# A change to a kernel

A Trainium2 kernel in raw Bass. Each change is traced through the code before it is run; then its result is given, and at the end why.

## The inputs

From the reference program:

~~~python
kernel_name = 'mk_adj_preln_d2_adj_r2_d7995d'
_drawn_inputs = setup_inputs
def setup_inputs(seed: int=0):
    np.random.seed(seed)
    _w = jnp.asarray
    def _rec_inputs():
        import jax
        import jax.numpy as jnp
        _gk = jax.random.key(seed)
        x = -0.0005207 + 1.001 * jax.random.normal(jax.random.fold_in(_gk, 1), (4096, 256), jnp.float32)
        _w = (1.0 + jnp.arange(4096, dtype=jnp.float32)) ** (-0.5)
        _w = _w / _w.mean()
        _pij = jnp.clip(0.00195312 * _w[:, None] * _w[None, :], 0.0, 1.0)
        _a = jax.random.uniform(jax.random.fold_in(_gk, 2), (4096, 4096)) < _pij
        _af = _a.astype(jnp.float32)
        adj = _af
        return (x, adj)
    x, adj = _rec_inputs()
    def _L0_gnn_setup():
        import jax, jax.numpy as jnp
        import numpy as np
        ALPHA = 0.2
        NEG_INF = -1000000000000.0
        key = jax.random.key(seed)
        k1, k2, k3, k4, k5 = jax.random.split(key, 5)
        N, F = (2048, 256)
        inp = jax.random.normal(k1, (N, F), dtype=jnp.float32)
        adj = jax.random.randint(k2, (N, N), 0, 2).astype(jnp.float32)
        W = jax.random.normal(k3, (F, F), dtype=jnp.float32) * (1.414 / np.sqrt(F))
        a = jax.random.normal(k4, (2 * F, 1), dtype=jnp.float32) * 0.05
        wtrans = jax.random.normal(k5, (2 * F, F), dtype=jnp.float32) * (1.414 / np.sqrt(1.5 * F))
        return {'inp': inp, 'adj': adj, 'W': W, 'a': a, 'wtrans': wtrans}
    _L0_gnn_all = _L0_gnn_setup()
    _L0_gnn_in = {k: v for k, v in _L0_gnn_all.items() if k in ('W', 'a', 'wtrans')}
    del _L0_gnn_all
    def _L1_gnn_setup():
        import jax, jax.numpy as jnp
        import numpy as np
        N = 4096
        D = 256
        L = 2
        NEG_SLOPE = 0.01
        def _gat_layer(x, W, adj):
            proj = x @ W
            Wh, Ws = jnp.split(proj, 2, axis=-1)
            scores = Wh @ Ws.T
            a = jax.nn.softmax(scores, axis=-1) * adj
            out = a @ Wh
            out = out + x
            return jax.nn.leaky_relu(out, NEG_SLOPE)
        key = jax.random.key(seed)
        k1, k2, k3 = jax.random.split(key, 3)
        inputs = jax.random.normal(k1, (N, D), dtype=jnp.float32)
        adj = jax.random.randint(k2, (N, N), 0, 2).astype(jnp.float32)
        W_stack = jax.random.normal(k3, (L, D, 2 * D), dtype=jnp.float32) * (1.0 / np.sqrt(D))
        return {'inputs': inputs, 'adj': adj, 'W_stack': W_stack}
    _L1_gnn_all = _L1_gnn_setup()
    _L1_gnn_in = {k: v for k, v in _L1_gnn_all.items() if k in ('W_stack',)}
    del _L1_gnn_all
    return {'x': x, 'adj': adj, 'L0_gnn_W': _L0_gnn_in['W'], 'L0_gnn_a': _L0_gnn_in['a'], 'L0_gnn_wtrans': _L0_gnn_in['wtrans'], 'L1_gnn_W_stack': _L1_gnn_in['W_stack']}
def setup_inputs(seed=0):
    import zlib
    import numpy as np
    out = dict(_drawn_inputs(seed))
    spreads = {}
    factors = {'L1_gnn_W_stack': 4.747}
    for name, (base, spread) in spreads.items():
        noise = np.random.default_rng([zlib.crc32(name.encode()), seed]).standard_normal(out[name].shape)
        drawn = base * np.exp(spread * noise) if base else spread * noise
        out[name] = jnp.asarray(drawn.astype(out[name].dtype))
    for name, factor in factors.items():
        out[name] = (out[name] * factor).astype(out[name].dtype)
    return out
~~~

## The kernel

This version passes the check below. Parts that the changes do not touch are left out, as marked.

~~~python
from contextlib import ExitStack
import concourse.bass as bass
from concourse import mybir
F32 = mybir.dt.float32
F32R = mybir.dt.float32r
ALU = mybir.AluOpType
ACT = mybir.ActivationFunctionType
AX = mybir.AxisListType.X
P = 128
BANK = 512
EPS = 1e-5
SLOPE_0 = 0.2
SLOPE_1 = 0.01
PENALTY = -1e30
LOWEST = -3e38
class Memory:
    def __init__(self, nc, ctx, phase):
        self.nc, self.ctx, self.phase = nc, ctx, phase
    def sbuf(self, name, shape, dtype=F32):
        return self.ctx.enter_context(self.nc.sbuf_tensor(f"{self.phase}_{name}", shape, dtype))
    def psum(self, name, shape):
        return self.ctx.enter_context(self.nc.psum_tensor(f"{self.phase}_{name}", shape, F32))
    def sem(self, name):
        return self.ctx.enter_context(self.nc.semaphore(f"{self.phase}_{name}"))
def wait(eng, sem, count):
    if not isinstance(count, int) or count > 0:
        eng.wait_ge(sem, count)
def in_register(eng, count):
    return count if isinstance(count, int) else eng.to_reg(count)
def pairs_of_tiles(eng, tiles, peel_last, step):
# ... lines 31 to 35 left out
    for t in range(tiles - peel_last, tiles):
        step(t, t % 2, t)
def identity_matrix(pool, ident, zeroed, made):
    pool.memset(ident[:], 0.0).then_inc(zeroed, 1)
    pool.wait_ge(zeroed, 1)
    pool.affine_select(out=ident[:], in_=ident[:], compare_op=ALU.not_equal, fill=1.0, base=0,
                       pattern=[[-1, P]], channel_multiplier=1).then_inc(made, 1)
def three_products(pe, out, lhs, rhs, first, last):
    (lhs_hi, lhs_lo), (rhs_hi, rhs_lo) = lhs, rhs
    pe.matmul(out, lhs_hi, rhs_hi, start=first, stop=False)
    pe.matmul(out, lhs_hi, rhs_lo, start=False, stop=False)
    return pe.matmul(out, lhs_lo, rhs_hi, start=False, stop=last)
class LayerNorm:
    def __init__(self, mem, tiles, width):
# ... lines 50 to 61 left out
        self.normed = mem.sem("normed")
    def statistics(self, dve, row, t):
        dve.bn_stats(self.stats[:, bass.ds(t, 1), :].rearrange("p a s -> p (a s)"), row).then_inc(self.stats_ready, 1)
    def join(self, dve, part, k):
        s, mean, var, diff = self.stats, self.mean[:, part], self.var[:, part], self.diff[:, part]
        dve.wait_ge(self.stats_ready, part.stop)
        dve.tensor_tensor(mean, s[:, part, 1], s[:, part, 4], ALU.add).then_inc(self.join_step, 1)
        dve.tensor_tensor(diff, s[:, part, 1], s[:, part, 4], ALU.subtract).then_inc(self.join_step, 1)
        dve.tensor_tensor(var, s[:, part, 2], s[:, part, 5], ALU.add).then_inc(self.join_step, 1)
        dve.wait_ge(self.join_step, 6 * k + 3)
        dve.tensor_scalar(mean, mean, 0.5, None, ALU.mult).then_inc(self.join_step, 1)
        dve.tensor_tensor(diff, diff, diff, ALU.mult).then_inc(self.join_step, 1)
        dve.tensor_scalar(var, var, 1.0 / self.width, EPS, ALU.mult, ALU.add).then_inc(self.join_step, 1)
        dve.wait_ge(self.join_step, 6 * k + 6)
        dve.scalar_tensor_tensor(out=var, in0=diff, scalar=0.25, in1=var, op0=ALU.mult,
                                 op1=ALU.add).then_inc(self.variance_ready, 1)
    def deviation(self, act, part, k):
        act.wait_ge(self.variance_ready, k + 1)
        act.activation(self.var[:, part], self.var[:, part], ACT.Sqrt).then_inc(self.deviation_ready, 1)
    def affine(self, dve, part, k):
        dve.wait_ge(self.deviation_ready, k + 1)
        dve.reciprocal(self.scale[:, part], self.var[:, part]).then_inc(self.affine_step, 1)
        dve.wait_ge(self.affine_step, 2 * k + 1)
        dve.scalar_tensor_tensor(out=self.shift[:, part], in0=self.mean[:, part], scalar=-1.0,
                                 in1=self.scale[:, part], op0=ALU.mult, op1=ALU.mult).then_inc(self.affine_step, 1)
    def apply(self, act, row, t):
        act.activation(row, row, ACT.Relu, bias=self.shift[:, bass.ds(t, 1)],
                       scale=self.scale[:, bass.ds(t, 1)]).then_inc(self.normed, 1)
def first_block(nc, x, adj, W, a, wtrans, x1_dram, x1_norm):
    N, D = x.shape
    T = N // P
    KT = D // P
    PIECE = 1024
    PIECES = N // PIECE
    GROUPS = N // BANK
    TURNS = BANK // P
    RING = 4
    with ExitStack() as ctx:
        keep = Memory(nc, ctx, "l0")
        h_hi = keep.sbuf("h_hi", [P, T, D], F32R)
        h_lo = keep.sbuf("h_lo", [P, T, D], F32R)
        r_row = keep.sbuf("r_row", [P, N])
        r_row_low = keep.sbuf("r_row_low", [P, N])
        s_high = keep.sbuf("s_high", [P, T])
        ident = keep.sbuf("ident", [P, P])
        wt_hi = keep.sbuf("wt_hi", [P, 2 * KT, D], F32R)
        wt_lo = keep.sbuf("wt_lo", [P, 2 * KT, D], F32R)
        with ExitStack() as inner:
            mem = Memory(nc, inner, "l0a")
            norm = LayerNorm(mem, T, D)
            rows = mem.sbuf("rows", [P, T, D])
            w_in = mem.sbuf("w_in", [P, KT, D])
            w_turned = mem.sbuf("w_turned", [P, KT, D])
            a_in = mem.sbuf("a_in", [P, 2 * KT])
            a_wide = mem.sbuf("a_wide", [P, 2 * KT, P])
            u_row = mem.sbuf("u_row", [P, 2, D])
            ones = mem.sbuf("ones", [P, P])
            wt_in = mem.sbuf("wt_in", [P, 2 * KT, D])
            junk = mem.sbuf("junk", [P, 2, D])
            r_col = mem.sbuf("r_col", [P, T])
            diag = mem.sbuf("diag", [P, 2, TURNS, P])
            turned = mem.psum("turned", [P, KT, D])
            u_psum = mem.psum("u_psum", [P, 2, D])
            r_psum = mem.psum("r_psum", [P, 2, BANK])
            PARTS = 4
            parts = [slice(k * T // PARTS, (k + 1) * T // PARTS) for k in range(PARTS)]
            rows_in = [mem.sem(f"rows_in{k}") for k in range(PARTS)]
            weights_in = mem.sem("weights_in")
            zeroed = mem.sem("zeroed")
            ident_made = mem.sem("ident_made")
            ones_made = mem.sem("ones_made")
            w_turns = mem.sem("w_turns")
            w_copied = mem.sem("w_copied")
            a_spread = mem.sem("a_spread")
            u_ready = mem.sem("u_ready")
            u_copied = mem.sem("u_copied")
            dots_done = mem.sem("dots_done")
            h_hi_made = mem.sem("h_hi_made")
            diag_made = mem.sem("diag_made")
            r_ready = mem.sem("r_ready")
            r_copied = mem.sem("r_copied")
            r_low_copied = mem.sem("r_low_copied")
            wt_hi_made = mem.sem("wt_hi_made")
            with nc.Block() as block:
                @block.sync
                def _(sp):
                    tiled = x.rearrange("(t p) d -> p t d", p=P)
                    for k, part in enumerate(parts):
                        sp.dma_start(rows[:, part, :], tiled[:, part, :]).then_inc(rows_in[k], 16)
                @block.gpsimd
                def _(pool):
                    pool.memset(ones[:], 1.0).then_inc(ones_made, 1)
                    identity_matrix(pool, ident, zeroed, ident_made)
                    pool.wait_ge(weights_in, 48)
                    pool.tensor_copy(wt_hi[:], wt_in[:]).then_inc(wt_hi_made, 1)
                    pool.wait_ge(wt_hi_made, 1)
                    pool.tensor_tensor(wt_lo[:], wt_in[:], wt_hi[:].bitcast(F32), ALU.subtract)
                    for k, part in enumerate(parts):
                        pool.wait_ge(h_hi_made, k + 1)
                        pool.tensor_tensor(h_lo[:, part, :], rows[:, part, :], h_hi[:, part, :].bitcast(F32),
                                           ALU.subtract)
                @block.scalar
                def _(act):
                    act.dma_start(w_in[:], W.rearrange("(k p) n -> p k n", p=P)).then_inc(weights_in, 16)
                    act.dma_start(a_in[:], a.rearrange("(k p) o -> p (k o)", p=P),
                                  allow_slow_non_contiguous=True).then_inc(weights_in, 16)
                    act.dma_start(wt_in[:], wtrans.rearrange("(k p) n -> p k n", p=P)).then_inc(weights_in, 16)
                    def norm_part(k):
                        norm.deviation(act, parts[k], k)
                        act.wait_ge(norm.affine_step, 2 * k + 2)
                        with act.Fori(parts[k].start, parts[k].stop) as t:
                            norm.apply(act, rows[:, bass.ds(t, 1), :].rearrange("p a d -> p (a d)"), t)
                        act.wait_ge(norm.normed, parts[k].stop)
                        act.copy(h_hi[:, parts[k], :], rows[:, parts[k], :]).then_inc(h_hi_made, 1)
                    def diagonals(g):
                        act.wait_ge(dots_done, 2 * TURNS * (g + 1))
                        wait(act, r_ready, g - 1)
                        for k in range(TURNS):
                            act.mul(diag[:, g % 2, k, :], ident[:], r_col[:, g * TURNS + k:g * TURNS + k + 1]
                                    ).then_inc(diag_made, 1)
                    def spread(g):
                        act.wait_ge(r_ready, g + 1)
                        act.copy(r_row[:, g * BANK:(g + 1) * BANK], r_psum[:, g % 2, :]).then_inc(r_copied, 1)
                    act.wait_ge(ident_made, 1)
                    per_part = GROUPS // PARTS
                    for k in range(PARTS + 2):
                        if k < PARTS:
                            norm_part(k)
                        if k >= 2:
                            for g in range((k - 2) * per_part, (k - 1) * per_part):
                                diagonals(g)
                                if g >= 1:
                                    spread(g - 1)
                    spread(GROUPS - 1)
                @block.vector
                def _(dve):
                    dve.wait_ge(weights_in, 48)
                    dve.wait_ge(ones_made, 1)
                    for k in range(2 * KT):
                        dve.tensor_scalar(a_wide[:, k, :], ones[:], a_in[:, k:k + 1],
                                          1.0 - SLOPE_0 if k < KT else 1.0, ALU.mult, ALU.mult
                                          ).then_inc(a_spread, 1)
                    dve.wait_ge(w_turns, 1)
                    dve.tensor_copy(w_turned[:], turned[:]).then_inc(w_copied, 1)
                    def dots(t):
                        row = rows[:, bass.ds(t, 1), :].rearrange("p a d -> p (a d)")
                        dve.wait_ge(norm.normed, t + 1)
                        wait(dve, dots_done, 2 * t)
                        for k, col in ((0, s_high), (1, r_col)):
                            dve.scalar_tensor_tensor(
                                out=junk[:, k, :], in0=row, scalar=1.0, in1=u_row[:, k, :], op0=ALU.mult,
                                op1=ALU.mult, accum_out=col[:, bass.ds(t, 1)]).then_inc(dots_done, 1)
                    def low_row(g):
                        cols = slice(g * BANK, (g + 1) * BANK)
                        dve.wait_ge(r_copied, g + 1)
                        dve.tensor_scalar(r_row_low[:, cols], r_row[:, cols], SLOPE_0, None, ALU.mult)
                    per_part = GROUPS // PARTS
                    for k in range(PARTS + 2):
                        if k < PARTS:
                            dve.wait_ge(rows_in[k], 16)
                            with dve.Fori(parts[k].start, parts[k].stop) as t:
                                norm.statistics(dve, rows[:, bass.ds(t, 1), :].rearrange("p a d -> p (a d)"), t)
                            norm.join(dve, parts[k], k)
                        if 1 <= k <= PARTS:
                            norm.affine(dve, parts[k - 1], k - 1)
                        if k == 1:
                            dve.wait_ge(u_ready, 1)
                            dve.tensor_copy(u_row[:], u_psum[:]).then_inc(u_copied, 1)
                            dve.wait_ge(u_copied, 1)
                        if k >= 2:
                            first = parts[k - 2].start
                            if first == 0:
                                dots(0)
                            with dve.Fori(max(first, 1), parts[k - 2].stop) as t:
                                dots(t)
                    for g in range(GROUPS):
                        low_row(g)
                @block.tensor
                def _(pe):
                    pe.wait_ge(ident_made, 1)
                    pe.wait_ge(weights_in, 48)
                    for k in range(KT):
                        for m in range(KT):
                            last = pe.transpose(turned[:, m, k * P:(k + 1) * P], w_in[:, k, m * P:(m + 1) * P],
                                                ident[:])
                    last.then_inc(w_turns, 1)
                    pe.wait_ge(w_copied, 1)
                    pe.wait_ge(a_spread, 2 * KT)
                    for half in range(2):
                        for k in range(KT):
                            last = pe.matmul(u_psum[:, half, :], a_wide[:, half * KT + k, :], w_turned[:, k, :],
                                             start=(k == 0), stop=(k == KT - 1))
                    last.then_inc(u_ready, 1)
                    for g in range(GROUPS):
                        pe.wait_ge(diag_made, TURNS * (g + 1))
                        wait(pe, r_copied, g - 1)
                        pe.matmul(r_psum[:, g % 2, :], ones[:], diag[:, g % 2, :, :].rearrange("p k n -> p (k n)"),
                                  start=True, stop=True).then_inc(r_ready, 1)
        with ExitStack() as inner:
            mem = Memory(nc, inner, "l0b")
            adj_pieces = mem.sbuf("adj_pieces", [P, PIECES, PIECE])
            score = mem.sbuf("score", [P, PIECE])
            pos = mem.sbuf("pos", [P, N])
            neg = mem.sbuf("neg", [P, 2, N])
# ... lines 266 to 279 left out
            acc = mem.psum("acc", [P, 2, BANK])
            means_psum = mem.psum("means_psum", [P, BANK])
            new_psum = mem.psum("new_psum", [P, BANK])
            adj_in = [mem.sem(f"adj_in{q}") for q in range(PIECES)]
            penalty_ready = mem.sem("penalty_ready")
            score_ready = mem.sem("score_ready")
            pos_masked = mem.sem("pos_masked")
            neg_masked = mem.sem("neg_masked")
# ... lines 288 to 307 left out
            LAG = 3
            G2 = 2 * GROUPS
            with nc.Block() as block:
                @block.sync
                def _(sp):
                    def load(t, q, free):
                        if free is not None:
                            wait(sp, neg_masked, free)
                        sp.dma_start(adj_pieces[:, q, :], adj[bass.ds(t * P, P), q * PIECE:(q + 1) * PIECE]
                                     ).then_inc(adj_in[q], 16)
                    for q in range(PIECES):
                        load(0, q, None)
                    for q in range(PIECES):
                        load(1, q, q + 1)
                    def step(t, u, known):
                        if known is None or known < T - 2:
                            for q in range(PIECES):
                                load(t + 2, q, PIECES * (t + 1) + q + 1)
                        wait(sp, x1_ready, t)
                        sp.dma_start(x_in[:], x[bass.ds(t * P, P), :]).then_inc(x_in_sem, 16)
                        if known != 0:
                            store(t - 1, 1 - u)
                    def store(t, u):
                        sp.dma_start(x1_dram[bass.ds(t * P, P), :], x1[:, u, :]).then_inc(x1_out[u], 16)
                    pairs_of_tiles(sp, T, 2, step)
                    sp.wait_ge(x1_ready, T)
                    store(T - 1, (T - 1) % 2)
                    for u in range(2):
                        sp.wait_ge(x1_out[u], 16 * (T // 2))
                @block.gpsimd
                def _(pool):
                    with pool.Fori(16, 16 * T + 16, 16) as arrived:
                        for q in range(PIECES):
                            pool.wait_ge(adj_in[q], 16)
                            pool.wait_ge(adj_in[q], arrived)
                            pool.tensor_scalar(adj_pieces[:, q, :], adj_pieces[:, q, :], 0.0, PENALTY,
                                               ALU.is_le, ALU.mult).then_inc(penalty_ready, 1)
                @block.scalar
                def _(act):
                    def exponential(t, q, sign, u):
# ... lines 348 to 351 left out
                        act.activation(piece, piece, ACT.Exp, bias=neg_max[:, u, sign:sign + 1],
                                       accum_out=sum_parts[:, u, sign, q:q + 1]).then_inc(done, 1)
                    def split(t, s):
                        n = G2 * t + s
                        act.wait_ge(turns, n + 1)
                        wait(act, products, n - RING + 1)
                        act.copy(turned_hi[:, s % RING, :], turn_psum[:, s % RING, :]).then_inc(hi_ready, 1)
                    def mean_rows(t, sign):
                        act.wait_ge(inverse_ready, t + 1)
                        wait(act, means_turned, t)
                        act.wait_ge(products, G2 * t + GROUPS * (sign + 1))
                        act.mul(means[:, sign, :], acc[:, sign, 0:D], inverse[:, sign:sign + 1]
                                ).then_inc(means_ready, 1)
                    def means_high(t):
                        act.wait_ge(means_turned, t + 1)
                        act.copy(means_hi[:], means_psum[:]).then_inc(means_hi_ready, 1)
                    def exp_low(t):
                        act.wait_ge(new_ready, t + 1)
                        wait(act, elu_ready, t)
                        act.activation(low[:], new_psum[:, 0:D], ACT.Relu, scale=-1.0).then_inc(low_ready, 1)
                        act.wait_ge(low_ready, t + 1)
# ... lines 373 to 398 left out
                def _(dve):
                    def masked(t, k, u, known_prep=None):
                        q, kind = divmod(k, 3)
                        cols = slice(q * PIECE, (q + 1) * PIECE)
                        if kind == 0:
                            if q == 0:
                                wait(dve, neg_max_ready, t)
                            wait(dve, turns, G2 * (t - 1) + 2 * q + 2)
                            dve.wait_ge(penalty_ready, PIECES * t + q + 1)
                            wait(dve, neg_masked, PIECES * t + q)
                            dve.scalar_tensor_tensor(
                                out=score[:], in0=r_row[:, cols], scalar=s_high[:, bass.ds(t, 1)],
                                in1=r_row_low[:, cols], op0=ALU.add, op1=ALU.max).then_inc(score_ready, 1)
                        elif kind == 1:
                            dve.wait_ge(score_ready, 1)
# ... lines 414 to 417 left out
                        else:
                            dve.tensor_tensor_reduce(neg[:, u, cols], adj_pieces[:, q, :], score[:], 1.0, LOWEST,
                                                     ALU.subtract, ALU.max, max_parts[:, 1, q:q + 1]
                                                     ).then_inc(neg_masked, 1)
                    def maxima(t, u):
                        dve.wait_ge(neg_masked, PIECES * (t + 1))
                        dve.tensor_reduce(neg_max[:, u, :], max_parts[:], AX, ALU.max, negate=True
                                          ).then_inc(neg_max_ready, 1)
# ... lines 426 to 431 left out
                    def totals(t, u):
                        dve.wait_ge(pos_exp, PIECES * (t + 1))
                        dve.wait_ge(neg_exp, PIECES * (t + 1))
                        wait(dve, means_ready, 2 * t)
                        for sign in range(2):
                            dve.tensor_reduce(total[:, sign:sign + 1], sum_parts[:, u, sign, :], AX, ALU.add,
# ... lines 438 to 444 left out
                    def finish_elu(t, u):
# ... lines 446 to 448 left out
                        dve.scalar_tensor_tensor(out=x1[:, u, :], in0=new_psum[:, 0:D], scalar=0.0, in1=low[:],
                                                 op0=ALU.max, op1=ALU.add).then_inc(elu_ready, 1)
                        dve.wait_ge(elu_ready, t + 1)
                        dve.wait_ge(x_in_sem, 16 * t + 16)
# ... lines 453 to 477 left out
                def _(pe):
                    def turn(t, s, u):
                        n = G2 * t + s
                        sign, g = divmod(s, GROUPS)
                        rows, done = ((pos, pos_exp), (neg[:, u, :], neg_exp))[sign]
                        pe.wait_ge(done, PIECES * t + g * BANK // PIECE + 1)
                        wait(pe, lo_ready, n - RING + 1)
                        for k in range(TURNS):
                            col = g * BANK + k * P
                            last = pe.transpose(turn_psum[:, s % RING, k * P:(k + 1) * P], rows[:, col:col + P],
                                                ident[:])
                        last.then_inc(turns, 1)
                    def weigh(t, s):
                        n = G2 * t + s
                        sign, g = divmod(s, GROUPS)
                        pe.wait_ge(hi_ready, n + 1)
                        pe.wait_ge(lo_ready, n + 1)
                        if g == 0:
                            wait(pe, means_ready, 2 * (t - 1) + sign + 1)
                        for k in range(TURNS):
                            j = g * TURNS + k
                            cols = slice(k * P, (k + 1) * P)
                            last = three_products(
                                pe, acc[:, sign, 0:D],
                                (turned_hi[:, s % RING, cols], turned_lo[:, s % RING, cols]),
                                (h_hi[:, j, :], h_lo[:, j, :]), j == 0, j == T - 1)
                        last.then_inc(products, 1)
                    def turn_means(t):
                        pe.wait_ge(means_ready, 2 * t + 2)
                        wait(pe, means_lo_ready, t)
                        for k in range(2 * KT):
                            last = pe.transpose(means_psum[:, k * P:(k + 1) * P],
                                                means[:, k // KT, (k % KT) * P:(k % KT + 1) * P], ident[:])
                        last.then_inc(means_turned, 1)
                    def project_means(t):
                        pe.wait_ge(means_lo_ready, t + 1)
                        wait(pe, elu_ready, t)
                        for k in range(2 * KT):
                            cols = slice(k * P, (k + 1) * P)
                            last = three_products(pe, new_psum[:, 0:D], (means_hi[:, cols], means_lo[:, cols]),
                                                  (wt_hi[:, k, :], wt_lo[:, k, :]), k == 0, k == 2 * KT - 1)
                        last.then_inc(new_ready, 1)
                    def step(t, u, known):
                        for s in range(G2):
                            turn(t, s, u)
                            if s >= LAG:
                                weigh(t, s - LAG)
                            elif known != 0:
                                weigh(t - 1, G2 - LAG + s)
                            if known != 0:
                                if s == 5:
                                    turn_means(t - 1)
                                if s == 7:
                                    project_means(t - 1)
                    pairs_of_tiles(pe, T, 2, step)
                    for s in range(G2 - LAG, G2):
                        weigh(T - 1, s)
                    turn_means(T - 1)
                    project_means(T - 1)
def attention_layer(nc, name, v, norm, W, adj, wh_dram, residual, result):
    N, D = v.shape
    T = N // P
    KT = D // P
    PIECE = 1024
    PIECES = N // PIECE
    GROUPS = N // BANK
    TURNS = BANK // P
    RING = 4
    SCORE_BANKS = 4
    TURN_BANKS = 2
    QUADS = T // TURNS
    with ExitStack() as ctx:
        keep = Memory(nc, ctx, name)
        ident = keep.sbuf("ident", [P, P])
# ... lines 552 to 555 left out
        with ExitStack() as inner:
# ... lines 557 to 564 left out
            OUTS = 2 * KT + TURNS * D // BANK
# ... lines 566 to 568 left out
            ident_made = mem.sem("ident_made")
            w_in_sem = mem.sem("w_in_sem")
# ... lines 571 to 606 left out
            def ring(o, u):
                return (OUTS * u + o) % RING
            with nc.Block() as block:
                @block.sync
                def _(sp):
                    sp.dma_start(w_in[:], W.rearrange("(k p) n -> p k n", p=P)).then_inc(w_in_sem, 16)
                    def load(c, u):
                        turned, stored = in_register(sp, c - 1), in_register(sp, 8 * (c - u))
                        wait(sp, v_turned, turned)
                        if norm is not None:
                            wait(sp, v_out[u], stored)
                        sp.dma_start(rows[:, u, :, :], by_tile[:, bass.ds(c * TURNS, TURNS), :]
                                     ).then_inc(rows_in[u], 16)
                        if norm is not None and not (isinstance(c, int) and c == 0):
                            store_rows(c - 1, 1 - u)
                    def store_rows(c, u):
                        sp.wait_ge(norm[1].normed, TURNS * (c + 1))
                        sp.dma_start(v_by_tile[:, bass.ds(c * TURNS, TURNS), :], rows[:, u, :, :]
                                     ).then_inc(v_out[u], 16)
                    def nothing(c, u):
                        pass
                    slots(sp, load, nothing)
                    if norm is not None:
                        store_rows(QUADS - 1, 1)
                        for u in range(2):
                            sp.wait_ge(v_out[u], 8 * QUADS)
                @block.gpsimd
                def _(pool):
                    identity_matrix(pool, ident, zeroed, ident_made)
                    def store_wh(c, u):
                        pool.wait_ge(out_lo_made, OUTS * c + KT)
                        for k in range(TURNS):
                            pool.dma_start(
                                wh_dram[bass.ds((c * TURNS + k) * P, P), :].rearrange("p (h n) -> p h n", n=P),
                                stage[:, u, :, :, k * P:(k + 1) * P].rearrange("p h k n -> p (h k) n")
                            ).then_inc(stage_out[u], 16)
                    def nothing(c, u):
                        pass
                    slots(pool, nothing, store_wh)
                    for u in range(2):
                        pool.wait_ge(stage_out[u], 16 * TURNS * QUADS // 2)
                @block.scalar
                def _(act):
                    if norm is not None:
                        norm[1].deviation(act, slice(0, T), 0)
                        act.wait_ge(norm[1].affine_step, 2)
                    def normalise(c, u):
                        if norm is not None:
                            act.wait_ge(rows_in[u], 8 * (c - u) + 16)
                            for k in range(TURNS):
                                norm[1].apply(act, rows[:, u, k, :], c * TURNS + k)
                    def turned_parts(c, u):
                        if isinstance(c, int) and c == 0:
                            normalise(0, 0)
                        act.wait_ge(v_turned, c + 1)
                        wait(act, out_ready, OUTS * (c - 1))
                        act.copy(vt_hi[:, u, :, :], vt_psum[:, u, :, :]).then_inc(vt_hi_made, 1)
                        if not (isinstance(c, int) and c == QUADS - 1):
                            normalise(c + 1, 1 - u)
                    def high_parts(c, u):
                        for o in range(OUTS):
                            act.wait_ge(out_ready, OUTS * c + o + 1)
                            if o == 0 and (not isinstance(c, int) or c > 1):
                                act.wait_ge(stage_out[u], 8 * TURNS * (c - u))
                            act.copy(split_to(o, c, u, True), out_psum[:, ring(o, u), :]).then_inc(out_hi_made, 1)
                    slots(act, turned_parts, high_parts)
                @block.vector
                def _(dve):
                    if norm is not None:
                        norm[1].join(dve, slice(0, T), 0)
                    dve.wait_ge(w_in_sem, 16)
                    dve.tensor_copy(w_hi[:], w_in[:]).then_inc(w_hi_made, 1)
                    dve.wait_ge(w_hi_made, 1)
                    if norm is not None:
                        norm[1].affine(dve, slice(0, T), 0)
                    dve.tensor_tensor(w_lo[:], w_in[:], w_hi[:].bitcast(F32), ALU.subtract).then_inc(w_lo_made, 1)
                    def turned_parts(c, u):
                        dve.wait_ge(vt_hi_made, c + 1)
                        dve.tensor_tensor(vt_lo[:, u, :, :], vt_psum[:, u, :, :], vt_hi[:, u, :, :].bitcast(F32),
                                          ALU.subtract).then_inc(vt_lo_made, 1)
                    def low_parts(c, u):
                        for o in range(OUTS):
                            dve.wait_ge(out_hi_made, OUTS * c + o + 1)
                            dve.tensor_tensor(split_to(o, c, u, False), out_psum[:, ring(o, u), :],
                                              split_to(o, c, u, True).bitcast(F32), ALU.subtract
                                              ).then_inc(out_lo_made, 1)
                    slots(dve, turned_parts, low_parts)
# ... lines 694 to 731 left out
        with ExitStack() as inner:
# ... lines 733 to 767 left out
            LOADS = 32 if residual is not None else 16
# ... lines 769 to 808 left out
                def _(act):
                    def exponential(t, q, u):
                        if q == 0:
                            act.wait_ge(neg_max_ready, t + 1)
                        piece = rows[:, u, q * PIECE:(q + 1) * PIECE]
                        act.activation(piece, piece, ACT.Exp, bias=neg_max[:, u:u + 1],
                                       accum_out=sum_parts[:, u, q:q + 1]).then_inc(exp_ready, 1)
                    def split(t, g):
                        n = GROUPS * t + g
                        act.wait_ge(turns, n + 1)
                        wait(act, products, n - RING + 1)
                        act.copy(turned_hi[:, g % RING, :], turn_psum[:, g % TURN_BANKS, :]).then_inc(hi_ready, 1)
                    for q in range(PIECES):
                        exponential(0, q, 0)
                    def step(t, u, known):
                        for g in range(GROUPS):
                            split(t, g)
                            if g < PIECES and known != T - 1:
                                exponential(t + 1, g, 1 - u)
                    pairs_of_tiles(act, T, 2, step)
# ... lines 829 to 942 left out
def build(nc, x, adj, W, a, wtrans, w_stack, out):
    N, D = x.shape
    x1 = nc.dram_tensor("x1_rows", (N, D), F32, kind="Internal").ap()
    h2 = nc.dram_tensor("h2_rows", (N, D), F32, kind="Internal").ap()
    v1 = nc.dram_tensor("v1_rows", (N, D), F32, kind="Internal").ap()
    wh = nc.dram_tensor("wh_tiles", (N, 2 * D), F32, kind="Internal").ap()
# ... lines 949 to 953 left out
_INS = ["x", "adj", "L0_gnn_W", "L0_gnn_a", "L0_gnn_wtrans", "L1_gnn_W_stack"]
def kernel(**inputs):
# ... lines 956 to 961 left out
    for name in _INS:
        arr = _np.ascontiguousarray(inputs[name])
        arrays[f"in_{name}_dram"] = arr
        args.append(nc.dram_tensor(f"in_{name}_dram", arr.shape, _mybir.dt.from_np(arr.dtype),
                                   kind="ExternalInput").ap())
    shape = inputs["x"].shape
    args.append(nc.dram_tensor("out_0_dram", shape, _mybir.dt.float32, kind="ExternalOutput").ap())
# ... lines 969 to 972 left out
~~~

## The check

Each version is built for the chip and then run in the instruction-level simulator with its race detector on. The run must end, and the outputs must be finite and agree with the reference within bounds. A version can fail by a data race, a semaphore race, a deadlock, NaN or inf, wrong values, a read of memory that it has not written, or a refusal by the build. The simulator fills memory that was never written with NaN and refuses most reads of bytes that still belong to an earlier tile. The race detector takes semaphore waits and drains, with what follows from them, as order. Queue order serves between TensorE's matmuls and transposes, except in the row-tile case below; on another engine it does not order a compute instruction's write after an earlier compute instruction's read, whatever the distance. It also counts as data races, when nothing orders them, two engines on one PSUM bank and 32-partition quadrant, reads included; two matmuls from different row tiles of one tiling mode into one bank and quadrant; and two Pool instructions in which different Q7 cores both read or both write the same 16 partitions, the cores being counted from each operand's start partition. A wait on an engine's compute instruction covers its earlier compute instructions. Most reads of SBUF or PSUM bytes last written under another tensor's name are refused, padding included.

## Change 1, to the kernel above

~~~diff
--- before.py
+++ after.py
@@ -106,27 +106,32 @@
         ident = keep.sbuf("ident", [P, P])
         wt_hi = keep.sbuf("wt_hi", [P, 2 * KT, D], F32R)
         wt_lo = keep.sbuf("wt_lo", [P, 2 * KT, D], F32R)
+        adj_pieces = keep.sbuf("adj_pieces", [P, PIECES, PIECE])
+        adj_in = [keep.sem(f"adj_in{q}") for q in range(PIECES)]
+        penalty_ready = keep.sem("penalty_ready")
         with ExitStack() as inner:
             mem = Memory(nc, inner, "l0a")
             norm = LayerNorm(mem, T, D)
             rows = mem.sbuf("rows", [P, T, D])
             w_in = mem.sbuf("w_in", [P, KT, D])
-            w_turned = mem.sbuf("w_turned", [P, KT, D])
+            w_turned = mem.sbuf("w_turned", [P, KT * D])
             a_in = mem.sbuf("a_in", [P, 2 * KT])
             a_wide = mem.sbuf("a_wide", [P, 2 * KT, P])
-            u_row = mem.sbuf("u_row", [P, 2, D])
+            u_wide = mem.sbuf("u_wide", [P, 2, KT, P])
             ones = mem.sbuf("ones", [P, P])
             wt_in = mem.sbuf("wt_in", [P, 2 * KT, D])
-            junk = mem.sbuf("junk", [P, 2, D])
-            r_col = mem.sbuf("r_col", [P, T])
-            diag = mem.sbuf("diag", [P, 2, TURNS, P])
-            turned = mem.psum("turned", [P, KT, D])
-            u_psum = mem.psum("u_psum", [P, 2, D])
+            h_turned = mem.sbuf("h_turned", [P, 2, KT, BANK])
+            turn_psum = mem.psum("turn_psum", [P, 2, KT, BANK])
+            u_psum = mem.psum("u_psum", [P, 2, KT, P])
             r_psum = mem.psum("r_psum", [P, 2, BANK])
+            s_psum = mem.psum("s_psum", [P, BANK])
             PARTS = 4
             parts = [slice(k * T // PARTS, (k + 1) * T // PARTS) for k in range(PARTS)]
+            per_part = GROUPS // PARTS
             rows_in = [mem.sem(f"rows_in{k}") for k in range(PARTS)]
-            weights_in = mem.sem("weights_in")
+            w_in_sem = mem.sem("w_in_sem")
+            a_in_sem = mem.sem("a_in_sem")
+            wt_in_sem = mem.sem("wt_in_sem")
             zeroed = mem.sem("zeroed")
             ident_made = mem.sem("ident_made")
             ones_made = mem.sem("ones_made")
@@ -135,10 +140,11 @@
             a_spread = mem.sem("a_spread")
             u_ready = mem.sem("u_ready")
             u_copied = mem.sem("u_copied")
-            dots_done = mem.sem("dots_done")
             h_hi_made = mem.sem("h_hi_made")
-            diag_made = mem.sem("diag_made")
+            h_turns = mem.sem("h_turns")
+            h_copied = [mem.sem(f"h_copied{k}") for k in range(KT)]
             r_ready = mem.sem("r_ready")
+            s_ready = mem.sem("s_ready")
             r_copied = mem.sem("r_copied")
             r_low_copied = mem.sem("r_low_copied")
             wt_hi_made = mem.sem("wt_hi_made")
@@ -148,24 +154,30 @@
                     tiled = x.rearrange("(t p) d -> p t d", p=P)
                     for k, part in enumerate(parts):
                         sp.dma_start(rows[:, part, :], tiled[:, part, :]).then_inc(rows_in[k], 16)
+                    for q in range(PIECES):
+                        sp.dma_start(adj_pieces[:, q, :], adj[0:P, q * PIECE:(q + 1) * PIECE]).then_inc(adj_in[q], 16)
                 @block.gpsimd
                 def _(pool):
                     pool.memset(ones[:], 1.0).then_inc(ones_made, 1)
                     identity_matrix(pool, ident, zeroed, ident_made)
-                    pool.wait_ge(weights_in, 48)
+                    pool.wait_ge(wt_in_sem, 16)
                     pool.tensor_copy(wt_hi[:], wt_in[:]).then_inc(wt_hi_made, 1)
                     pool.wait_ge(wt_hi_made, 1)
                     pool.tensor_tensor(wt_lo[:], wt_in[:], wt_hi[:].bitcast(F32), ALU.subtract)
+                    for q in range(PIECES):
+                        pool.wait_ge(adj_in[q], 16)
+                        pool.tensor_scalar(adj_pieces[:, q, :], adj_pieces[:, q, :], 0.0, PENALTY,
+                                           ALU.is_le, ALU.mult).then_inc(penalty_ready, 1)
                     for k, part in enumerate(parts):
                         pool.wait_ge(h_hi_made, k + 1)
                         pool.tensor_tensor(h_lo[:, part, :], rows[:, part, :], h_hi[:, part, :].bitcast(F32),
                                            ALU.subtract)
                 @block.scalar
                 def _(act):
-                    act.dma_start(w_in[:], W.rearrange("(k p) n -> p k n", p=P)).then_inc(weights_in, 16)
+                    act.dma_start(w_in[:], W.rearrange("(k p) n -> p k n", p=P)).then_inc(w_in_sem, 16)
                     act.dma_start(a_in[:], a.rearrange("(k p) o -> p (k o)", p=P),
-                                  allow_slow_non_contiguous=True).then_inc(weights_in, 16)
-                    act.dma_start(wt_in[:], wtrans.rearrange("(k p) n -> p k n", p=P)).then_inc(weights_in, 16)
+                                  allow_slow_non_contiguous=True).then_inc(a_in_sem, 16)
+                    act.dma_start(wt_in[:], wtrans.rearrange("(k p) n -> p k n", p=P)).then_inc(wt_in_sem, 16)
                     def norm_part(k):
                         norm.deviation(act, parts[k], k)
                         act.wait_ge(norm.affine_step, 2 * k + 2)
@@ -173,93 +185,112 @@
                             norm.apply(act, rows[:, bass.ds(t, 1), :].rearrange("p a d -> p (a d)"), t)
                         act.wait_ge(norm.normed, parts[k].stop)
                         act.copy(h_hi[:, parts[k], :], rows[:, parts[k], :]).then_inc(h_hi_made, 1)
-                    def diagonals(g):
-                        act.wait_ge(dots_done, 2 * TURNS * (g + 1))
-                        wait(act, r_ready, g - 1)
-                        for k in range(TURNS):
-                            act.mul(diag[:, g % 2, k, :], ident[:], r_col[:, g * TURNS + k:g * TURNS + k + 1]
-                                    ).then_inc(diag_made, 1)
-                    def spread(g):
+                    def copy_turned(g):
+                        act.wait_ge(h_turns, g + 1)
+                        wait(act, s_ready, g - 1)
+                        act.copy(h_turned[:, g % 2, 0, :], turn_psum[:, g % 2, 0, :]).then_inc(h_copied[0], 1)
+                    def take_r(g):
                         act.wait_ge(r_ready, g + 1)
                         act.copy(r_row[:, g * BANK:(g + 1) * BANK], r_psum[:, g % 2, :]).then_inc(r_copied, 1)
-                    act.wait_ge(ident_made, 1)
-                    per_part = GROUPS // PARTS
-                    for k in range(PARTS + 2):
+                    norm_part(0)
+                    for k in range(1, PARTS + 1):
                         if k < PARTS:
                             norm_part(k)
-                        if k >= 2:
-                            for g in range((k - 2) * per_part, (k - 1) * per_part):
-                                diagonals(g)
-                                if g >= 1:
-                                    spread(g - 1)
-                    spread(GROUPS - 1)
+                        for g in range((k - 1) * per_part, k * per_part):
+                            copy_turned(g)
+                            if g >= 1:
+                                take_r(g - 1)
+                    take_r(GROUPS - 1)
                 @block.vector
                 def _(dve):
-                    dve.wait_ge(weights_in, 48)
+                    def take_statistics(k):
+                        dve.wait_ge(rows_in[k], 16)
+                        with dve.Fori(parts[k].start, parts[k].stop) as t:
+                            norm.statistics(dve, rows[:, bass.ds(t, 1), :].rearrange("p a d -> p (a d)"), t)
+                        norm.join(dve, parts[k], k)
+                    def copy_turned(g):
+                        dve.wait_ge(h_turns, g + 1)
+                        wait(dve, s_ready, g - 1)
+                        dve.tensor_copy(h_turned[:, g % 2, 1, :], turn_psum[:, g % 2, 1, :]
+                                        ).then_inc(h_copied[1], 1)
+                    def take_low_r(g):
+                        dve.wait_ge(r_ready, g + 1)
+                        dve.tensor_scalar(r_row_low[:, g * BANK:(g + 1) * BANK], r_psum[:, g % 2, :], SLOPE_0, None,
+                                          ALU.mult).then_inc(r_low_copied, 1)
+                    take_statistics(0)
+                    dve.wait_ge(a_in_sem, 16)
                     dve.wait_ge(ones_made, 1)
                     for k in range(2 * KT):
                         dve.tensor_scalar(a_wide[:, k, :], ones[:], a_in[:, k:k + 1],
                                           1.0 - SLOPE_0 if k < KT else 1.0, ALU.mult, ALU.mult
                                           ).then_inc(a_spread, 1)
+                    norm.affine(dve, parts[0], 0)
                     dve.wait_ge(w_turns, 1)
-                    dve.tensor_copy(w_turned[:], turned[:]).then_inc(w_copied, 1)
-                    def dots(t):
-                        row = rows[:, bass.ds(t, 1), :].rearrange("p a d -> p (a d)")
-                        dve.wait_ge(norm.normed, t + 1)
-                        wait(dve, dots_done, 2 * t)
-                        for k, col in ((0, s_high), (1, r_col)):
-                            dve.scalar_tensor_tensor(
-                                out=junk[:, k, :], in0=row, scalar=1.0, in1=u_row[:, k, :], op0=ALU.mult,
-                                op1=ALU.mult, accum_out=col[:, bass.ds(t, 1)]).then_inc(dots_done, 1)
-                    def low_row(g):
-                        cols = slice(g * BANK, (g + 1) * BANK)
-                        dve.wait_ge(r_copied, g + 1)
-                        dve.tensor_scalar(r_row_low[:, cols], r_row[:, cols], SLOPE_0, None, ALU.mult)
-                    per_part = GROUPS // PARTS
-                    for k in range(PARTS + 2):
+                    dve.tensor_copy(w_turned[:], turn_psum[:, 0, 0, :]).then_inc(w_copied, 1)
+                    for k in range(1, PARTS + 2):
                         if k < PARTS:
-                            dve.wait_ge(rows_in[k], 16)
-                            with dve.Fori(parts[k].start, parts[k].stop) as t:
-                                norm.statistics(dve, rows[:, bass.ds(t, 1), :].rearrange("p a d -> p (a d)"), t)
-                            norm.join(dve, parts[k], k)
-                        if 1 <= k <= PARTS:
-                            norm.affine(dve, parts[k - 1], k - 1)
+                            take_statistics(k)
+                            norm.affine(dve, parts[k], k)
                         if k == 1:
                             dve.wait_ge(u_ready, 1)
-                            dve.tensor_copy(u_row[:], u_psum[:]).then_inc(u_copied, 1)
-                            dve.wait_ge(u_copied, 1)
+                            dve.tensor_copy(u_wide[:], u_psum[:]).then_inc(u_copied, 1)
                         if k >= 2:
-                            first = parts[k - 2].start
-                            if first == 0:
-                                dots(0)
-                            with dve.Fori(max(first, 1), parts[k - 2].stop) as t:
-                                dots(t)
-                    for g in range(GROUPS):
-                        low_row(g)
+                            for g in range((k - 2) * per_part, (k - 1) * per_part):
+                                copy_turned(g)
+                                if g >= 1:
+                                    take_low_r(g - 1)
+                    take_low_r(GROUPS - 1)
+                    dve.wait_ge(s_ready, GROUPS)
+                    dve.tensor_copy(s_high[:], s_psum[:, 0:T])
                 @block.tensor
                 def _(pe):
                     pe.wait_ge(ident_made, 1)
-                    pe.wait_ge(weights_in, 48)
+                    pe.wait_ge(w_in_sem, 16)
                     for k in range(KT):
                         for m in range(KT):
-                            last = pe.transpose(turned[:, m, k * P:(k + 1) * P], w_in[:, k, m * P:(m + 1) * P],
-                                                ident[:])
+                            last = pe.transpose(turn_psum[:, 0, 0, m * D + k * P:m * D + (k + 1) * P],
+                                                w_in[:, k, m * P:(m + 1) * P], ident[:])
                     last.then_inc(w_turns, 1)
                     pe.wait_ge(w_copied, 1)
                     pe.wait_ge(a_spread, 2 * KT)
                     for half in range(2):
+                        for m in range(KT):
+                            for k in range(KT):
+                                last = pe.matmul(u_psum[:, half, m, :], w_turned[:, k * D + m * P:k * D + (m + 1) * P],
+                                                 a_wide[:, half * KT + k, :], start=(k == 0), stop=(k == KT - 1))
+                    last.then_inc(u_ready, 1)
+                    def turn_group(g):
+                        pe.wait_ge(norm.normed, TURNS * (g + 1))
                         for k in range(KT):
-                            last = pe.matmul(u_psum[:, half, :], a_wide[:, half * KT + k, :], w_turned[:, k, :],
+                            wait(pe, h_copied[k], g - 1)
+                        for i in range(TURNS):
+                            for k in range(KT):
+                                last = pe.transpose(turn_psum[:, g % 2, k, i * P:(i + 1) * P],
+                                                    rows[:, g * TURNS + i, k * P:(k + 1) * P], ident[:])
+                        last.then_inc(h_turns, 1)
+                    def scores_of_group(g):
+                        for k in range(KT):
+                            pe.wait_ge(h_copied[k], g + 1)
+                        wait(pe, r_copied, g - 1)
+                        wait(pe, r_low_copied, g - 1)
+                        for k in range(KT):
+                            last = pe.matmul(r_psum[:, g % 2, :], u_wide[:, 1, k, :], h_turned[:, g % 2, k, :],
                                              start=(k == 0), stop=(k == KT - 1))
-                    last.then_inc(u_ready, 1)
-                    for g in range(GROUPS):
-                        pe.wait_ge(diag_made, TURNS * (g + 1))
-                        wait(pe, r_copied, g - 1)
-                        pe.matmul(r_psum[:, g % 2, :], ones[:], diag[:, g % 2, :, :].rearrange("p k n -> p (k n)"),
-                                  start=True, stop=True).then_inc(r_ready, 1)
+                        last.then_inc(r_ready, 1)
+                        for i in range(TURNS):
+                            t = g * TURNS + i
+                            for k in range(KT):
+                                last = pe.matmul(s_psum[:, t:t + 1], h_turned[:, g % 2, k, i * P:(i + 1) * P],
+                                                 u_wide[:, 0, k, 0:1], start=(k == 0), stop=(k == KT - 1))
+                        last.then_inc(s_ready, 1)
+                    turn_group(0)
+                    pe.wait_ge(u_copied, 1)
+                    for g in range(1, GROUPS):
+                        turn_group(g)
+                        scores_of_group(g - 1)
+                    scores_of_group(GROUPS - 1)
         with ExitStack() as inner:
             mem = Memory(nc, inner, "l0b")
-            adj_pieces = mem.sbuf("adj_pieces", [P, PIECES, PIECE])
             score = mem.sbuf("score", [P, PIECE])
             pos = mem.sbuf("pos", [P, N])
             neg = mem.sbuf("neg", [P, 2, N])
@@ -280,8 +311,6 @@
             acc = mem.psum("acc", [P, 2, BANK])
             means_psum = mem.psum("means_psum", [P, BANK])
             new_psum = mem.psum("new_psum", [P, BANK])
-            adj_in = [mem.sem(f"adj_in{q}") for q in range(PIECES)]
-            penalty_ready = mem.sem("penalty_ready")
             score_ready = mem.sem("score_ready")
             pos_masked = mem.sem("pos_masked")
             neg_masked = mem.sem("neg_masked")
@@ -311,12 +340,9 @@
                 @block.sync
                 def _(sp):
                     def load(t, q, free):
-                        if free is not None:
-                            wait(sp, neg_masked, free)
+                        wait(sp, neg_masked, free)
                         sp.dma_start(adj_pieces[:, q, :], adj[bass.ds(t * P, P), q * PIECE:(q + 1) * PIECE]
                                      ).then_inc(adj_in[q], 16)
-                    for q in range(PIECES):
-                        load(0, q, None)
                     for q in range(PIECES):
                         load(1, q, q + 1)
                     def step(t, u, known):
@@ -336,7 +362,7 @@
                         sp.wait_ge(x1_out[u], 16 * (T // 2))
                 @block.gpsimd
                 def _(pool):
-                    with pool.Fori(16, 16 * T + 16, 16) as arrived:
+                    with pool.Fori(32, 16 * T + 16, 16) as arrived:
                         for q in range(PIECES):
                             pool.wait_ge(adj_in[q], 16)
                             pool.wait_ge(adj_in[q], arrived)
~~~

### Trace

**Step 1. Hunks in order** (T=32, KT=2, PIECES=4, GROUPS=8, TURNS=4, PARTS=4, per_part=2).
- Keep scope: `adj_pieces`, `adj_in`, `penalty_ready` move into the outer `keep`.
- Inner buffers: `w_turned` becomes flat; `u_wide` and `h_turned` are new; `junk`, `r_col`, `diag` go. PSUM is now `turn_psum`, `u_psum`, `r_psum`, `s_psum`. `weights_in` splits into three semaphores.
- Semaphores: `h_turns`, `h_copied[0..1]`, `s_ready` in; `dots_done`, `diag_made` out.
- SP: first adjacency loads move into this block. Pool: the first penalty pass moves too.
- ACT: `copy_turned`, `take_r` replace `diagonals`, `spread`, starting at loop index 1.
- DVE: `take_statistics`, `copy_turned`, `take_low_r`, then the `s_high` copy.
- PE: transposed W, wide u, `turn_group`, `scores_of_group`.
- Second block: loads for tile 0 and their declarations leave; Pool loop starts at 32.

**Step 2. Space.** Does `adj_pieces` still fit beside the inner buffers? Keep, in bytes per partition: h_hi and h_lo 65536, r_row and r_row_low 32768, s_high 128, ident 512, wt pair 8192, adj_pieces 16384, giving 123520. Inner: rows 32768, h_turned 8192, wt_in 4096, four of 2048, ones 512, a_in 16, and roughly 1.4 KiB for norm, giving about 55 KB. The total near 179 KB is under the roughly 208 KiB that the Trainium skill's SBUF page gives. PSUM: 4 + 1 + 2 + 1 = 8 banks, exactly all of them.

**Step 3. Adjacency counts.** SP brings each `adj_in[q]` to 16 in block one, and Pool makes `penalty_ready` 4. Block two loads tile 1 after `neg_masked` q+1, which brings 32, and Pool starts at `arrived` = 32. DVE's printed wait `PIECES * t + q + 1` for t=0 is met by 1..4. The counts agree.

**Step 4. Algebra of u.** The transposes place W[kP+c, mP+p] at `turn_psum[p, 0, 0, m*D + k*P + c]`. The slice `w_turned[:, k*D + m*P : ...]` as stationary, times `a_wide[:, half*KT+k, :]`, sums over output features of block k and gives u for input feature mP+i, repeated over 128 columns. That is the right layout for `u_wide`. The four groups in the `u_psum` bank run one after another. Each start clears bits and not data (the Trainium skill's PSUM page), so finished groups survive.

**Step 5. Algebra of r and s.** `h_turned[q, slot, k, i*P+c]` holds rows[c, 4g+i, kP+q]. The r matmul gives the same r on every partition; the s matmul gives column t with one value per row. `s_psum` columns 0..31 are all written before `s_ready` 8, and DVE reads `0:T`. Values would be right once every stage runs.

**Step 6. Slot reuse.** For g=2, PE waits `h_copied[k]` ≥ 1 before overwriting `turn_psum` slot 0; copies of g=2 wait `s_ready` ≥ 1 before overwriting `h_turned` slot 0. For g=0 the earlier W read from the same bank is closed by `pe.wait_ge(w_copied, 1)`. For g=7 the counts are 6 and 6, again group 5's. Reuse is covered.

**Step 7. Startup by hand.** DVE: `take_statistics(0)` makes `variance_ready` 1. ACT `norm_part(0)` gives `deviation_ready` 1 and waits `affine_step` 2. DVE spreads a, runs `norm.affine(dve, parts[0], 0)`, and `affine_step` reaches 2. ACT applies tiles 0..7, so `normed` is 8. PE turns W, DVE copies it, and PE computes u: `u_ready` 1.
DVE k=1: statistics of part 1, then affine 1 waits `deviation_ready` ≥ 2. ACT k=1 begins with `norm_part(1)`, whose deviation makes it 2. Affine 1 runs, `affine_step` is 4, and DVE copies `u_wide`, so `u_copied` is 1. DVE handles no group in k=1, since groups need `if k >= 2`.

**Step 8. Does ACT k=1 get through its groups?** After `norm_part(1)` it takes g=0 and g=1. `copy_turned(0)` waits `h_turns` ≥ 1: PE `turn_group(0)` gives it. `copy_turned(1)` waits `h_turns` ≥ 2: PE passes `u_copied` and runs `turn_group(1)`, needing `normed` 8. Both copies finish; `h_copied[0]` is 2. Next, for g=1, comes `take_r(0)`: `act.wait_ge(r_ready, g + 1)`, which is `r_ready` ≥ 1.

**Step 9. Who raises `r_ready` to 1?** PE in `scores_of_group(0)`, after `pe.wait_ge(h_copied[k], g + 1)` for both k. `h_copied[1]` is incremented only by DVE's `copy_turned(0)`, in DVE iteration k=2. In that iteration these lines come first: `take_statistics(k)` and `norm.affine(dve, parts[k], k)` with k=2. The statistics and join finish, making `variance_ready` 3. Affine opens with `dve.wait_ge(self.deviation_ready, k + 1)`, that is ≥ 3.

**Step 10. Who raises `deviation_ready` to 3?** Only ACT's `norm.deviation(act, parts[2], 2)` inside `norm_part(2)`, in ACT iteration k=2, behind `take_r(0)` of iteration 1. The ring is closed: ACT at `r_ready` ≥ 1 waits for PE; PE at `h_copied[1]` ≥ 1 waits for DVE; DVE at `deviation_ready` ≥ 3 waits for ACT. Each wait blocks its in-order instruction stream, and each semaphore has one producer. The values at rest are `r_ready` 0, `h_copied[1]` 0, `deviation_ready` 2. No timing avoids this. The old ACT loop consumed a part's groups at `k >= 2`; the new one does so at index 1 while DVE still starts at 2.

**Step 11. Remaining places.** `take_r(g)` and `take_low_r(g)` both read bank `g % 2` of `r_psum` after `r_ready`, on two engines. For g=3, ACT reads in its k=3 and DVE in its k=4, which has no affine wait, so nothing printed orders them. That would be a PSUM bank conflict, but DVE never gets past affine 2 to reach any `take_low_r`. Pool's penalty pass waits for `adj_in[q]`, and its `h_lo` pass waits for `h_hi_made`; neither enters the ring.

**Step 12. Weighing.** The three-engine ring of steps 8 to 10 is certain on every schedule and comes before the unordered reads of `r_psum`. The forecast is a deadlock in the first block, with ACT, PE and DVE stopped while group 0's scores are pending.

Verdict before the run: it deadlocks (chance of passing: 2 in 100).

### Result

The version deadlocked.

~~~text
DeadlockException: Deadlock detected!
simulate(): machine quiescent with 49 timeline(s) still parked — deadlock:
  core 0 I-148: parked on SemWait { wait: SyncWait { sync_type: semaphore, id: 136, ant_name: Some("l0a_r_ready"), wait_mode: sem_ge_imm, wait_value: Some(1), wait_reg: None }, receive_overhead_ns: 8 }
  core 0 I-345: parked on SemWait { wait: SyncWait { sync_type: semaphore, id: 114, ant_name: Some("l0a_norm_deviation_ready"), wait_mode: sem_ge_imm, wait_value: Some(3), wait_reg: None }, receive_overhead_ns: 7 }
  core 0 I-462: parked on SemWait { wait: SyncWait { sync_type: semaphore, id: 135, ant_name: Some("l0a_h_copied1"), wait_mode: sem_ge_imm, wait_value: Some(1), wait_reg: None }, receive_overhead_ns: 29 }
[cut]
~~~

## Trying a fix

Steps 8 to 10 found it: I-148 waits `r_ready` 1 (ACT), I-345 `deviation_ready` 3 (DVE), I-462 `h_copied1` 1 (PE). ACT must take groups one index later, as DVE does. Step 11's unordered `r_psum` reads, hidden behind the ring, need `take_low_r` to follow `r_copied`.

~~~diff
--- before.py
+++ after.py
@@ -194,8 +194,8 @@
                         act.copy(r_row[:, g * BANK:(g + 1) * BANK], r_psum[:, g % 2, :]).then_inc(r_copied, 1)
                     norm_part(0)
-                    for k in range(1, PARTS + 1):
+                    for k in range(1, PARTS + 2):
                         if k < PARTS:
                             norm_part(k)
-                        for g in range((k - 1) * per_part, k * per_part):
+                        for g in range(max(k - 2, 0) * per_part, (k - 1) * per_part):
                             copy_turned(g)
                             if g >= 1:
@@ -215,5 +215,5 @@
                                         ).then_inc(h_copied[1], 1)
                     def take_low_r(g):
-                        dve.wait_ge(r_ready, g + 1)
+                        dve.wait_ge(r_copied, g + 1)
                         dve.tensor_scalar(r_row_low[:, g * BANK:(g + 1) * BANK], r_psum[:, g % 2, :], SLOPE_0, None,
                                           ALU.mult).then_inc(r_low_copied, 1)
~~~

ACT now runs `norm_part(2)` before `take_r(0)`, so DVE passes affine 2 and copies group 0. Index 1 gives an empty group range; indices 2 to 5 cover groups 0 to 7. DVE's new wait on `r_copied` also implies `r_ready`, and ACT raises it before the next `norm_part`, so no ring returns. PE already waits for both readers. No space changes. The remaining risk is a hidden fault in the new matmul path. Chance of passing: 88 in 100.

The patched version passed the check.

The pass confirms the ring and its cure; the patched version was not run on a chip. Both ACT and DVE now take groups from index 2, and the `r_copied` wait orders their reads of `r_psum`, a hunk that no run tested alone. The patch gives up ACT's group work at index 1, before `norm_part(2)`. "ACT must take groups one index later" is too strong: starting DVE's groups at index 1 also breaks the ring by the code.

## Why change 1 failed

The deciding rule comes from the code: each stream is in order, and each awaited increment lies behind its producer's own blocked wait. Before the change, ACT and DVE both took a part's rows at `k >= 2`, so `norm_part(2)` never stood behind work that DVE had yet to feed.

The doubt of step 11 has its rule in the check: reads of one PSUM bank and 32-partition quadrant by two engines need an order. The old `low_row` made no such read: it took `r_row` from SBUF after `r_copied`.

A chip would hang too, since the Trainium skill's page on debugging hangs names unsatisfiable semaphore waits as a cause (not run).

The trace in hindsight. The forecast was right, by the true cause. Steps 8 to 10 decided it, and they hold. The norm share in step 2 rests on the left-out `__init__`.

The doubt of step 11 was never reached in the failing run. By the code it is real: ACT's `take_r(3)` and DVE's `take_low_r(3)` both wait only for `r_ready` ≥ 4 before reading `r_psum` slot 1. In the patched version `take_low_r` still reads `r_psum`, but after `r_copied`, so it follows ACT's read. The pass also supports the space, algebra and count checks of steps 2 to 6 in the simulator.

To carry over. When a change re-stages loops on several engines that feed one another, walk the engines' streams together. For each wait, follow the awaited increment back through its producer's stream and that producer's own earlier unmet waits. The chain must not come back to the wait it began with, directly or through a third engine.
